# A change to a kernel

A Trainium2 kernel in Tile for eight cores. Each change is traced through the code before it is run; then its result is given, and at the end why.

## The inputs

From the reference program:

~~~python
kernel_name = 'mk_seq_preln_d1_jaxref_r8_66da82'
_drawn_inputs = setup_float32
def setup_float32(seed: int=0):
    np.random.seed(seed)
    _w = jnp.asarray
    def _L0_attn_setup():
        import jax, jax.numpy as jnp
        import numpy as np
        key = jax.random.key(0)
        ks = jax.random.split(key, 6)
        Bsz, S, H, N = (4, 512, 128, 32)
        return {'x': jax.random.normal(ks[0], (Bsz, S, H), jnp.float32), 'A': jax.random.normal(ks[1], (N, N), jnp.float32) * 0.01, 'Bm': jax.random.normal(ks[2], (N, N), jnp.float32) * 0.01, 'C': jax.random.normal(ks[3], (H, N), jnp.float32) * 0.01, 'D': jnp.full((H,), 0.01, jnp.float32), 'W_in': jax.random.normal(ks[4], (N, H), jnp.float32) / np.sqrt(H).astype(np.float32), 'b_in': jnp.zeros((N,), jnp.float32)}
    _L0_attn_in = _L0_attn_setup()
    def _L0_ffn_setup():
        import jax, jax.numpy as jnp
        import numpy as np
        D_MODEL = 128
        NUM_EXPERTS = 8
        HIDDEN = 512
        TOP_K = 2
        key = jax.random.key(0)
        ks = jax.random.split(key, 6)
        x = jax.random.normal(ks[0], (2, 128, D_MODEL), dtype=jnp.float32)
        gate_w = jax.random.normal(ks[1], (NUM_EXPERTS, D_MODEL), dtype=jnp.float32) * (1.0 / np.sqrt(D_MODEL))
        w1 = jax.random.normal(ks[2], (NUM_EXPERTS, HIDDEN, D_MODEL), dtype=jnp.float32) * (1.0 / np.sqrt(D_MODEL))
        b1 = jax.random.normal(ks[3], (NUM_EXPERTS, HIDDEN), dtype=jnp.float32) * 0.01
        w2 = jax.random.normal(ks[4], (NUM_EXPERTS, D_MODEL, HIDDEN), dtype=jnp.float32) * (1.0 / np.sqrt(HIDDEN))
        b2 = jax.random.normal(ks[5], (NUM_EXPERTS, D_MODEL), dtype=jnp.float32) * 0.01
        return {'x': x, 'gate_w': gate_w, 'w1': w1, 'b1': b1, 'w2': w2, 'b2': b2}
    _L0_ffn_in = _L0_ffn_setup()
    _d = {'L0_attn_x': _L0_attn_in['x'], 'L0_attn_A': _L0_attn_in['A'], 'L0_attn_Bm': _L0_attn_in['Bm'], 'L0_attn_C': _L0_attn_in['C'], 'L0_attn_D': _L0_attn_in['D'], 'L0_attn_W_in': _L0_attn_in['W_in'], 'L0_attn_b_in': _L0_attn_in['b_in'], 'L0_ffn_gate_w': _L0_ffn_in['gate_w'], 'L0_ffn_w1': _L0_ffn_in['w1'], 'L0_ffn_b1': _L0_ffn_in['b1'], 'L0_ffn_w2': _L0_ffn_in['w2'], 'L0_ffn_b2': _L0_ffn_in['b2']}
    _x0 = _d['L0_attn_x']
    _d['L0_attn_x'] = jax.random.normal(jax.random.fold_in(jax.random.key(0), 1), (16, 256, 128), dtype=_x0.dtype)
    del _x0
    return _d
def setup_float32(seed=0):
    import zlib
    import numpy as np
    out = dict(_drawn_inputs(seed))
    spreads = {'L0_attn_D': (0.009999999776482582, 0.6), 'L0_attn_b_in': (0.0, 0.8)}
    factors = {'L0_attn_A': 8.0,
     'L0_attn_Bm': 3.528,
     'L0_attn_C': 3.329,
     'L0_attn_W_in': 3.179,
     'L0_ffn_b1': 8.0,
     'L0_ffn_b2': 8.0}
    for name, (base, spread) in spreads.items():
        noise = np.random.default_rng([zlib.crc32(name.encode()), seed]).standard_normal(out[name].shape)
        drawn = base * np.exp(spread * noise) if base else spread * noise
        out[name] = jnp.asarray(drawn.astype(out[name].dtype))
    for name, factor in factors.items():
        out[name] = (out[name] * factor).astype(out[name].dtype)
    return out
def setup_inputs():
    return {k: jnp.asarray(v).astype(jnp.bfloat16) for k, v in setup_float32(0).items()}
~~~

## The kernel

This version passes the check below.

~~~python
import math
import concourse.bass as bass
from concourse import mybir
from concourse.masks import make_identity
from concourse.libnrt import (
    PhysicalAddress,
    get_dma_mask_from_physical,
    logical_to_physical_core_id,
)
CORES = ("core_a", "core_b", "hbm")
BF = mybir.dt.bfloat16
F32 = mybir.dt.float32
ACTF = mybir.ActivationFunctionType
ALU = mybir.AluOpType
POOL = mybir.EngineType.Pool
ORDERED = {mybir.EngineType.PE, mybir.EngineType.Activation, mybir.EngineType.DVE, mybir.EngineType.Pool}
EPS = 1e-5
def input_shard_spec():
    return {"L0_attn_x": (CORES, None, None)}
def kernel(tc, ins, outs):
    nc = tc.nc
    V, S, T, G = nc.vector, nc.scalar, nc.tensor, nc.gpsimd
    x_in = ins["L0_attn_x"]
    out = outs[0]
    x_view = x_in.rearrange("s (c j) d -> (s c) j d", j=4)
    out_view = out.rearrange("(r s) (c j) d -> (s c) r j d", s=2, j=4)
    groups = [list(range(8))]
    with (
        tc.tile_pool(name="const", bufs=1) as cp,
        tc.tile_pool(name="work", bufs=1) as wp,
        tc.tile_pool(name="hs", bufs=3) as hp,
        tc.tile_pool(name="ps", bufs=1, space=bass.MemoryType.PSUM) as pp,
    ):
        x = cp.tile([128, 4, 128], BF, name="x")
        XR = cp.tile([128, 512], BF, name="XR")
        W1T = cp.tile([128, 8, 512], BF, name="W1T")
        W2T = cp.tile([128, 4, 8, 128], BF, name="W2T")
        PA = cp.tile([32, 32], BF, name="PA")
        wi = cp.tile([32, 128], BF, name="wi")
        wic = cp.tile([128, 128], BF, name="wic")
        bm = cp.tile([32, 32], BF, name="bm")
        bi = cp.tile([32, 1], BF, name="bi")
        bip = cp.tile([128, 1], BF, name="bip")
        rmb = cp.tile([128, 1], BF, name="rmb")
        cn = cp.tile([128, 128], BF, name="cn")
        gn = cp.tile([128, 128], BF, name="gn")
        b1n = cp.tile([32, 128], BF, name="b1n")
        b2d = cp.tile([128, 4, 128], BF, name="b2d")
        nc.sync.dma_start(out=PA[:], in_=ins["L0_attn_A"][:, :])
        nc.scalar.dma_start(out=x[:], in_=x_view)
        nc.sync.dma_start(out=wi[:], in_=ins["L0_attn_W_in"][:, :])
        nc.sync.dma_start_transpose(out=XR[:], in_=x_in.rearrange("s t d -> (s t) d"))
        nc.sync.dma_start(out=bi[:], in_=ins["L0_attn_b_in"][:].unsqueeze(1))
        w1v = ins["L0_ffn_w1"].rearrange("e h d -> (e h) d")
        w2v = ins["L0_ffn_w2"].rearrange("e d h -> (e d) h")
        for a, b in ((0, 2), (2, 5), (5, 8)):
            nc.sync.dma_start_transpose(
                out=W1T[:, a:b, :].rearrange("d e h -> d (e h)"), in_=w1v[512 * a : 512 * b, :]
            )
            nc.sync.dma_start_transpose(
                out=W2T[:, :, a:b, :].rearrange("p c e d -> p c (e d)"), in_=w2v[128 * a : 128 * b, :]
            )
        def ps_s(shape, dt=F32, name="s"):
            return pp.tile(shape, dt, name=name, tag="s", bufs=2)
        def ps_h(shape, dt=F32, name="hh"):
            return pp.tile(shape, dt, name=name, tag="h", bufs=4)
        warm = cp.tile([128, 1], F32, name="warm")
        epst = cp.tile([128, 1], F32, name="epst")
        euler = cp.tile([128, 4], F32, name="euler")
        def powers(n, name):
            return cp.tile([128, n, 32], BF, name=name)
        TW = powers(8, "TW")
        TR = powers(5, "TR")
        TS = powers(6, "TS")
        TQ = powers(8, "TQ")
        TV = powers(4, "TV")
        PB = powers(8, "PB")
        PX = powers(5, "PX")
        PR = powers(5, "PR")
        T8 = powers(4, "T8")
        ones = cp.tile([128, 128], BF, name="ones")
        sel = cp.tile([128, 128], BF, name="sel")
        cen = cp.tile([128, 128], BF, name="cen")
        gc = cp.tile([128, 2, 8], BF, name="gc")
        ident = cp.tile([128, 128], BF, name="ident")
        pieces = (slice(0, 2), slice(2, 4))
        parts = [(0, (1, 8)), (1, (1, 3)), (1, (3, 7)), (1, (7, 8))]
        recv = [cp.tile([128, r1 - r0, 2, 128], BF, name="recv%d" % i) for i, (_, (r0, r1)) in enumerate(parts)]
        bmT = cp.tile([128, 32], BF, name="bmT")
        bmT4 = cp.tile([128, 4, 32], BF, name="bmT4")
        gT = cp.tile([128, 8], BF, name="gT")
        CT = cp.tile([128, 136], BF, name="CT")
        BD = cp.tile([128, 4, 136], BF, name="BD")
        b1T = cp.tile([128, 8, 4], F32, name="b1T")
        bB = cp.tile([128, 1], F32, name="bB")
        U = cp.tile([128, 4, 32], BF, name="U")
        UT = cp.tile([128, 2, 64], BF, name="UT")
        QP = cp.tile([128, 4, 4, 32], BF, name="QP")
        QD = cp.tile([128, 7, 32], BF, name="QD")
        E = cp.tile([128, 2, 64], BF, name="E")
        cwb = cp.tile([128, 128], BF, name="cwb")
        XRv = XR[:].rearrange("d (sc j) -> d j sc", j=4)
        P1 = PA[:]
        order = tc.manual_schedule(engines=ORDERED)
        order.__enter__()
        G.dma_start(out=bm[:], in_=ins["L0_attn_Bm"][:, :])
        make_identity(nc, ident[:])
        V.memset(warm[:], 1.0)
        V.memset(ones[:], 1.0)
        for t in (TW, PX, PB, T8, TR, bmT, wic, rmb, epst, cn, gn, sel):
            V.memset(t[:], EPS if t is epst else 0.0)
        V.memset(sel[32:33, :], 1.0)
        G.memset(bip[:], 0.0)
        for dst in (TW[0:32, 4, :], PB[0:32, 0, :]):
            G.tensor_copy(out=dst, in_=ident[0:32, 0:32])
        G.dma_start(out=cn[:, 0:32], in_=ins["L0_attn_C"][:, :])
        G.dma_start(out=cn[:, 32:33], in_=ins["L0_attn_D"][:].unsqueeze(1))
        S.activation(out=warm[:], in_=warm[:], func=ACTF.Sqrt)
        S.dma_start(out=gn[0:8, :], in_=ins["L0_ffn_gate_w"][:, :])
        def fill(n, w=4, alloc=ps_h):
            p = alloc([128, 128 * w], name="fill")
            for _ in range(n):
                T.matmul(
                    p[:].rearrange("a (w b) -> a w b", w=w), ones[:],
                    ones[:].unsqueeze(1).to_broadcast([128, w, 128]), start=True, stop=True,
                )
        def step(parts):
            ps = []
            for dst, lhsT, rhs, n, eng in parts:
                p = ps_h([lhsT.shape[-1], n, 32], name="pw")
                T.matmul(p[:], lhsT, rhs, start=True, stop=True)
                ps.append(p)
            def evict(i):
                dst, _, _, _, eng = parts[i]
                if eng is S:
                    S.copy(out=dst, in_=ps[i][0:32])
                else:
                    V.tensor_copy(out=dst, in_=ps[i][0:32])
            return evict
        st1 = wp.tile([128, 4, 6], F32, name="st1")
        mv1 = wp.tile([128, 4, 2], F32, name="mv1")
        rs1 = wp.tile([128, 4], F32, name="rs1")
        wjunk = wp.tile([32, 128], F32, name="wjunk")
        rmean = wp.tile([32, 1], F32, name="rmean")
        Vp = wp.tile([128, 32], BF, name="Vp")
        yl = [pp.tile([128, 2, 136], F32, name="yl", tag="y", bufs=2) for _ in range(2)]
        def four(t, i):
            return t[:, i : i + 4, :].rearrange("m j n -> m (j n)")
        def warmup(n):
            for _ in range(n):
                T.matmul(yl[1][:, 0, 0:128], ones[:], ones[:], start=True, stop=True)
        V.transpose(out=TW[0:32, 3, :], in_=P1)
        for t in (TS, TQ, TV, PR):
            V.memset(t[:], 0.0)
        T_ = TW[0:32]
        warmup(17)
        ev = step([(PX[0:32, 0:1], T_[:, 3, :], PA[:].unsqueeze(1), 1, S), (T_[:, 2:3], P1, T_[:, 3:4], 1, V)])
        warmup(3)
        ev(0)
        ev(1)
        ev = step([
            (PB[0:32, 1:2], four(TW, 2), PX[:, 0:1], 1, S), (TW[0:32, 0:2], four(PX, 0), TW[:, 2:4], 2, S),
        ])
        T.matmul(yl[0][:, :, 0:128], ident[:], x[:, 0:2, :], start=True, stop=False)
        warmup(2)
        V.bn_stats(out=st1[:, 0, :], in_=x[:, 0, :])
        ev(0)
        ev(1)
        S.activation(out=wjunk[:], in_=wi[:], func=ACTF.Copy, scale=-1.0 / 128.0, accum_out=rmean[:])
        V.transpose(out=bmT[0:32, :], in_=bm[:])
        V.tensor_copy(out=wic[0:32, :], in_=wi[:])
        V.bn_stats(out=st1[:, 1, :], in_=x[:, 1, :])
        G.tensor_copy(out=TR[0:32, 0, :], in_=TW[0:32, 3, :])
        G.tensor_scalar(out=cen[:], in0=ident[:], scalar1=-1.0 / 128.0, scalar2=None, op0=ALU.add)
        G.tensor_copy(out=TS[0:32, 0, :], in_=TW[0:32, 3, :])
        ev = step([
            (PB[0:32, 2:3], four(TW, 0), PB[:, 1:2], 1, S), (T8[0:32, 0:1], four(PB, 1), TW[:, 0:1], 1, S),
        ])
        vps = ps_s([128, 32])
        T.matmul(vps[:], wic[:], bmT[:], start=True, stop=False)
        warmup(3)
        V.bn_stats(out=st1[:, 2, :], in_=x[:, 2, :])
        V.tensor_copy(out=rmb[0:32, :], in_=rmean[:])
        ev(0)
        ev(1)
        V.bn_stats(out=st1[:, 3, :], in_=x[:, 3, :])
        for j in range(4):
            V.bn_aggr(out=mv1[:, j, :], in_=st1[:, j, :])
        ev = step([
            (PB[0:32, 3:5], four(T8, 0), PB[:, 1:3], 2, V), (TR[0:32, 1:2], four(PB, 2), T8[:, 0:1], 1, S),
        ])
        T.matmul(vps[:], rmb[:].to_broadcast([128, 128]), bmT[:], start=False, stop=True)
        gps = ps_h([128, 8])
        T.matmul(gps[:], gn[:], ident[:, 0:8], start=True, stop=True)
        ev(1)
        ev(0)
        S.activation(out=rs1[:], in_=mv1[:, :, 1], func=ACTF.Sqrt, bias=epst[:], scale=1.0)
        V.tensor_copy(out=Vp[:], in_=vps[:])
        S.copy(out=gT[:], in_=gps[:])
        warmup(2)
        T.matmul(yl[1][:, :, 0:128], ident[:], x[:, 2:4, :], start=True, stop=False)
        ev = step([
            (PX[0:32, 1:2], four(TR, 1), PB[:, 4:5], 1, S), (TS[0:32, 1:3], four(PB, 4), TR[:, 0:2], 2, V),
        ])
        wps = ps_s([128, 4, 32])
        for j in range(4):
            T.matmul(wps[:, j, :], XRv[:, j, :], Vp[:], start=True, stop=True)
        gcb = ps_h([128, 8])
        T.matmul(gcb[:], cen[:], gT[:], start=True, stop=True)
        qps = ps_h([128, 4, 32])
        T.matmul(qps[:], TW[:, 1:5, :].rearrange("m j n -> m (j n)"), PB[:, 0:4, :], start=True, stop=True)
        ev(0)
        V.reciprocal(out=rs1[:], in_=rs1[:])
        ev(1)
        V.tensor_tensor(out=U[:], in0=wps[:], in1=rs1[:].unsqueeze(2).to_broadcast([128, 4, 32]), op=ALU.mult)
        G.tensor_copy(out=bmT4[:], in_=bmT[:].unsqueeze(1).to_broadcast([128, 4, 32]))
        G.tensor_copy(out=TQ[0:32, 0, :], in_=TW[0:32, 3, :])
        G.tensor_copy(out=PR[0:32, 0, :], in_=ident[0:32, 0:32])
        G.memset(E[:], 0.0)
        G.memset(QD[:, 4:7], 0.0)
        G.tensor_copy(out=bip[0:32, :], in_=bi[:])
        G.tensor_copy(out=TQ[0:32, 1, :], in_=TS[0:32, 1, :])
        G.memset(b2d[:], 0.0)
        G.memset(cwb[:], 0.0)
        G.memset(euler[:], math.e)
        p6 = [ps_h([128, 3, 32]), ps_h([128, 40])]
        T.matmul(p6[0][:], four(PX, 1), TS[:, 0:3], start=True, stop=True)
        T.matmul(p6[1][:, 0:32], four(TS, 2), PX[:, 1, :], start=True, stop=True)
        bbp = ps_s([128, 1])
        T.matmul(bbp[:], bmT4[:].rearrange("p j n -> p (j n)"), bip[:], start=True, stop=True)
        cps = ps_h([128, 128], BF)
        T.transpose(out=cps[:], in_=cn[:], identity=ident[:])
        tps = ps_s([128, 128], BF)
        T.transpose(out=tps[:], in_=U[:].rearrange("p j n -> p (j n)"), identity=ident[:])
        def qp_ev(i):
            S.copy(
                out=QP[:, 2 * i : 2 * i + 2], in_=qps[:, 2 * i : 2 * i + 2, :].unsqueeze(2).to_broadcast([128, 2, 4, 32])
            )
        qp_ev(0)
        V.tensor_copy(out=gc[:, 0, :], in_=gcb[:])
        V.tensor_copy(out=bB[:], in_=bbp[:])
        V.tensor_copy(out=TQ[0:32, 2:5, :], in_=p6[0][0:32])
        V.tensor_tensor(out=gc[:, 1, :], in0=gcb[:], in1=gc[:, 0, :], op=ALU.subtract)
        S.copy(out=PR[0:32, 1, :], in_=p6[1][0:32, 0:32])
        qp_ev(1)
        S.copy(out=CT[:, 0:128], in_=cps[:])
        V.tensor_scalar(
            out=UT[:].rearrange("k s c -> k (s c)"), in0=tps[:], scalar1=bB[:], scalar2=None, op0=ALU.add
        )
        p7 = ps_h([128, 5, 32])
        T.matmul(p7[:, 4, :], four(TQ, 4), PR[:, 1, :], start=True, stop=True)
        T.matmul(p7[:, 0:4, :], four(PR, 1), TQ[:, 0:4, :], start=True, stop=True)
        S.copy(out=PR[0:32, 2, :], in_=p7[0:32, 4, :])
        S.copy(out=TV[0:32], in_=p7[0:32, 0:4, :])
        cgp = ps_s([128, 8])
        for i in range(2):
            T.matmul(cgp[:], cn[:], gc[:, i, :], start=i == 0, stop=i == 1)
        S.copy(out=CT[:, 128:136], in_=cgp[:])
        sp1 = [ps_s([128, 64]), ps_h([128, 64])]
        for sq in range(2):
            for k in range(4):
                T.matmul(
                    sp1[sq][:, k:64], QP[:, k].rearrange("p q n -> p (q n)"), UT[:, sq, 0 : 64 - k],
                    start=k == 0, stop=k == 3,
                )
        G.dma_start(out=b1n[:], in_=ins["L0_ffn_b1"].rearrange("e (hc p) -> (e hc) p", p=128))
        for j in range(4):
            G.dma_start(out=b2d[8 * j : 8 * j + 8, j, :], in_=ins["L0_ffn_b2"][:, :])
        for q in range(4):
            for sq, eng in ((0, V.tensor_copy), (1, S.copy)):
                eng(out=E[32 * q : 32 * q + 32, sq, 4 * q : 64], in_=sp1[sq][32 * q : 32 * q + 32, 0 : 64 - 4 * q])
        dps = ps_h([128, 4, 32])
        T.matmul(dps[:, 0:3, :], four(TQ, 0), PR[:, 0:3], start=True, stop=True)
        T.matmul(dps[:, 3, :], four(TV, 0), PR[:, 2, :], start=True, stop=True)
        V.tensor_copy(out=QD[:, 0:4], in_=dps[:])
        gps_ = []
        for q in range(2):
            gp = ps_h([128, 2, 136])
            for jj in range(2):
                j = 2 * q + jj
                T.matmul(
                    gp[:, jj, :], four(TW, 4 - j), CT[:],
                    start=True, stop=True,
                )
            gps_.append(gp)
        S.copy(out=BD[:, 0:2, :], in_=gps_[0][:])
        V.tensor_copy(out=BD[:, 2:4, :], in_=gps_[1][:])
        sp2 = ps_s([128, 2, 64])
        for m in range(4):
            T.matmul(
                sp2[:, :, 16 * m + 1 : 64], four(QD, m), E[:, :, 0 : 63 - 16 * m], start=m == 0, stop=m == 3
            )
        V.tensor_tensor(out=UT[0:32, :, 1:64], in0=sp2[0:32, :, 1:64], in1=UT[0:32, :, 1:64], op=ALU.add)
        for h in range(2):
            for jj in range(2):
                for i in range(2):
                    T.matmul(yl[h][:, jj, 128:136], XRv[:, 2 * h + jj, :], gc[:, i, :], start=False, stop=False)
            T.matmul(
                yl[h][:], sel[:], CT[:].unsqueeze(1).to_broadcast([128, 2, 136]), start=False, stop=False,
            )
            T.matmul(
                yl[h][:], UT[:].rearrange("k s c -> k (s c)"), BD[:, 2 * h : 2 * h + 2, :],
                start=False, stop=True,
            )
        b1p = ps_h([128, 32], BF)
        T.transpose(out=b1p[:], in_=b1n[:], identity=ident[0:32, 0:32])
        fill(14, 1)
        st2 = wp.tile([128, 4, 6], F32, name="st2")
        mv2 = wp.tile([128, 4, 2], F32, name="mv2")
        rs2 = wp.tile([128, 4], F32, name="rs2")
        xn = [wp.tile([128, 128], BF, name="xn%d" % j) for j in range(4)]
        XN = wp.tile([128, 4, 128], BF, name="XN")
        def stats(h):
            for jj in range(2):
                V.bn_stats(out=st2[:, 2 * h + jj, :], in_=yl[h][:, jj, 0:128])
        def aggr(j0, j1):
            for j in range(j0, j1):
                V.bn_aggr(out=mv2[:, j, :], in_=st2[:, j, :])
        def root(h):
            hs_ = slice(2 * h, 2 * h + 2)
            S.activation(out=rs2[:, hs_], in_=mv2[:, hs_, 1], func=ACTF.Sqrt, bias=epst[:], scale=1.0)
        def recip(h):
            hs_ = slice(2 * h, 2 * h + 2)
            V.reciprocal(out=rs2[:, hs_], in_=rs2[:, hs_])
        def norm(j):
            V.tensor_scalar(
                out=xn[j][:], in0=yl[j // 2][:, j % 2, 0:128], scalar1=mv2[:, j, 0:1],
                scalar2=rs2[:, j : j + 1], op0=ALU.subtract, op1=ALU.mult,
            )
        nb2 = wp.tile([128, 4], F32, name="nb2")
        def shift(j):
            V.scalar_tensor_tensor(
                out=nb2[:, j : j + 1], in0=mv2[:, j, 0:1], scalar=-1.0, in1=rs2[:, j : j + 1],
                op0=ALU.mult, op1=ALU.mult,
            )
        def norm_act(j):
            S.activation(
                out=xn[j][:], in_=acc[:, j, :], func=ACTF.Identity, bias=nb2[:, j : j + 1], scale=rs2[:, j : j + 1]
            )
        def turn(h):
            tp2 = ps_s([128, 2, 128], BF)
            for jj in range(2):
                T.transpose(out=tp2[:, jj, :], in_=xn[2 * h + jj][:], identity=ident[:])
            return tp2
        def put(h, tp2):
            V.tensor_copy(out=XN[:, 2 * h : 2 * h + 2, :], in_=tp2[:])
        acl = wp.tile([128, 4, 136], F32, name="acl")
        acc, logit = acl[:, :, 0:128], acl[:, :, 128:136]
        stats(0)
        aggr(0, 1)
        aggr(1, 2)
        root(0)
        S.copy(out=acl[:, 0:2, :], in_=yl[0][:])
        stats(1)
        S.copy(out=acl[:, 2:4, :], in_=yl[1][:])
        recip(0)
        aggr(2, 4)
        root(1)
        shift(1)
        norm(0)
        norm_act(1)
        recip(1)
        shift(3)
        norm(2)
        norm_act(3)
        S.copy(out=b1T[:].rearrange("p e c -> p (e c)"), in_=b1p[:])
        tp = turn(0)
        fill(4, 1)
        put(0, tp)
        m8 = wp.tile([128, 4, 8], F32, name="m8")
        is1 = wp.tile([128, 4, 8], F32, name="is1")
        is2 = wp.tile([128, 4, 8], F32, name="is2")
        dl = wp.tile([128, 4], F32, name="dl")
        p1 = wp.tile([128, 4], F32, name="p1")
        p2 = wp.tile([128, 4], F32, name="p2")
        cw = wp.tile([128, 4, 8], F32, name="cw")
        def wide(v):
            return v.unsqueeze(2).to_broadcast([128, 4, 8])
        def gate_a():
            for j in range(4):
                V.max(out=m8[:, j, :], in_=logit[:, j, :])
            V.tensor_tensor(out=dl[:], in0=m8[:, :, 1], in1=m8[:, :, 0], op=ALU.subtract)
        def gate_b():
            V.tensor_tensor(out=dl[:], in0=dl[:], in1=rs2[:], op=ALU.mult)
            G.tensor_tensor(out=p2[:], in0=euler[:], in1=dl[:], op=ALU.pow)
        def gate_m(k, dst):
            V.tensor_tensor(
                out=dst[:], in0=logit, in1=m8[:, :, k : k + 1].to_broadcast([128, 4, 8]), op=ALU.is_ge
            )
        def gate_c():
            V.tensor_scalar(out=p1[:], in0=p2[:], scalar1=1.0, scalar2=None, op0=ALU.add)
            gate_m(0, is1)
        def gate_d():
            V.reciprocal(out=p1[:], in_=p1[:])
            gate_m(1, is2)
        def gate_e():
            V.tensor_tensor(out=p2[:], in0=p2[:], in1=p1[:], op=ALU.mult)
            V.tensor_tensor(out=is1[:], in0=is1[:], in1=wide(p1[:]), op=ALU.mult)
            V.tensor_tensor(out=is2[:], in0=is2[:], in1=wide(p2[:]), op=ALU.mult)
            V.tensor_tensor(out=cw[:], in0=is1[:], in1=is2[:], op=ALU.max)
            G.tensor_copy(out=cwb[:, 0:32], in_=cw[:].rearrange("p j e -> p (j e)"))
        cT = wp.tile([128, 128], BF, name="cT")
        def b2_a():
            ctp = pp.tile([128, 128], BF, name="ctp", tag="y", bufs=2)
            T.transpose(out=ctp[:], in_=cwb[:], identity=ident[:])
            V.tensor_copy(out=cT[:], in_=ctp[:])
        def b2_b():
            b2p = pp.tile([128, 4, 128], F32, name="b2p", tag="y", bufs=2)
            T.matmul(b2p[:], cT[:], b2d[:], start=True, stop=True)
            V.tensor_tensor(out=acc, in0=b2p[:], in1=acc, op=ALU.add)
        ob = [cp.tile([128, p.stop - p.start, 128], BF, name="ob%d" % i) for i, p in enumerate(pieces)]
        place = {j: (i, j - p.start) for i, p in enumerate(pieces) for j in range(p.start, p.stop)}
        def ps_y(shape, dt=F32, name="yy"):
            return pp.tile(shape, dt, name=name, tag="y", bufs=2)
        def up_mm(e, js, banks=None, after={}):
            n = len(js)
            hs = hp.tile([128, 4, 128 * n], BF, name="hs", tag="hs%d" % n, bufs=4 if n == 2 else 3)
            h = []
            for hc, bank in enumerate(banks or (ps_h, ps_h, ps_h, ps_y)):
                h.append(bank([128, 128 * n], name="h"))
                T.matmul(
                    h[hc][:], W1T[:, e, 128 * hc : 128 * hc + 128], XN[:, js[0] : js[-1] + 1, :], start=True, stop=True,
                )
                if hc in after:
                    after[hc]()
            return hs, h
        def up_ev(e, hs, h, hc, eng):
            bias = b1T[:, e, hc : hc + 1]
            if eng is S:
                S.activation(out=hs[:, hc, :], in_=h[hc][:], func=ACTF.Relu, bias=bias)
            else:
                V.tensor_scalar(out=hs[:, hc, :], in0=h[hc][:], scalar1=bias, scalar2=0.0, op0=ALU.add, op1=ALU.max)
        def up(e, js, dve=3, banks=None):
            hs, h = up_mm(e, js, banks)
            for hc in range(4):
                up_ev(e, hs, h, hc, V if hc == dve else S)
            return hs
        def down_mm(e, js, hs, base=0, bank=ps_s):
            o = bank([128, len(js), 128], name="o")
            for jj, j in enumerate(js):
                for hc in range(4):
                    T.matmul(
                        o[:, jj, :], hs[:, hc, 128 * (j - base) : 128 * (j - base) + 128], W2T[:, hc, e, :],
                        start=hc == 0, stop=hc == 3,
                    )
            return o
        def down_ev(e, js, o):
            for jj, j in enumerate(js):
                i, k = place[j]
                V.scalar_tensor_tensor(
                    out=ob[i][:, k, :] if e == 7 else acc[:, j, :], in0=o[:, jj, :],
                    scalar=cw[:, j, e : e + 1], in1=acc[:, j, :], op0=ALU.mult, op1=ALU.add,
                )
        def down_last(e, js, hs, base):
            o = [ps_h([128, 1, 128], name="ol") for _ in js]
            for hc in (0, 1, 3, 2):
                for jj, j in enumerate(js):
                    T.matmul(
                        o[jj][:, 0, :], hs[:, hc, 128 * (j - base) : 128 * (j - base) + 128], W2T[:, hc, e, :],
                        start=hc == 0, stop=hc == 2,
                    )
            for jj, j in enumerate(js):
                down_ev(e, [j], o[jj])
        def down(e, js, hs, base=0):
            down_ev(e, js, down_mm(e, js, hs, base))
        lo, hi, al = [0, 1], [2, 3], [0, 1, 2, 3]
        gate_a()
        h0l, t0l = up_mm(0, lo, [ps_h] * 4, {0: lambda: put(1, turn(1))})
        gate_b()
        h0h, t0h = up_mm(0, hi, [ps_y, ps_y, ps_s, ps_s])
        for hc in range(3):
            up_ev(0, h0l, t0l, hc, S)
        up_ev(0, h0l, t0l, 3, V)
        up_ev(0, h0h, t0h, 0, S)
        up_ev(0, h0h, t0h, 1, V)
        up_ev(0, h0h, t0h, 2, S)
        up_ev(0, h0h, t0h, 3, V)
        h1, t1 = up_mm(1, al, [ps_h] * 4)
        for hc in (0, 1, 3):
            up_ev(1, h1, t1, hc, S)
        gate_c()
        gate_d()
        gate_e()
        up_ev(1, h1, t1, 2, V)
        def first():
            o = [down_mm(0, lo, h0l), down_mm(0, hi, h0h, 2)]
            down_ev(0, lo, o[0])
            down_ev(0, hi, o[1])
        h2, t2 = up_mm(2, al, [ps_y, ps_h, ps_h, ps_h], {0: first})
        for hc in range(4):
            up_ev(2, h2, t2, hc, V if hc == 3 else S)
        down_ev(1, al, down_mm(1, al, h1, bank=ps_y))
        b2_a()
        h3 = up(3, al, banks=[ps_h, ps_h, ps_h, ps_s])
        down(2, al, h2)
        b2_b()
        pid = nc.sync.partition_id()
        with tc.collective(replica_groups=groups, shared_outs=[r[:] for r in recv], sems=4) as cc:
            def send(hf):
                js = pieces[hf]
                for arm in tc.SwitchCoreId([POOL]):
                    rank = arm.logical % 8
                    base = arm.logical - rank
                    phys = [
                        logical_to_physical_core_id(base + r, arm.node_id_4, trn_type="TRN2")
                        for r in range(8)
                    ]
                    for i, (piece, (r0, r1)) in enumerate(parts):
                        if piece != hf:
                            continue
                        if rank == 0:
                            cc.wait_entry_barrier(synchronizes=[recv[i][:]])
                            inc = sum(
                                get_dma_mask_from_physical(phys[r], phys[0]).bit_count() for r in range(r0, r1)
                            )
                            cc.wait_inc(cc.sems[i], inc, acquire=[recv[i][:]])
                        elif r0 <= rank < r1:
                            pa = PhysicalAddress.from_phys(phys[0], node_id=arm.node_id_4)
                            cc.remote_dma(
                                recv[i][:, rank - r0], ob[hf][:], remote_sem=cc.sems[i],
                                pid=pa.pnc, routing_id=pa.rid,
                                dma_engine_mask=get_dma_mask_from_physical(phys[rank], phys[0]),
                            )
                with tc.If(pid == 0):
                    nc.sync.dma_start(out=out_view[:, 0, js, :], in_=ob[hf][:])
                    for i, (piece, (r0, r1)) in enumerate(parts):
                        if piece == hf:
                            nc.sync.dma_start(out=out_view[:, r0:r1, js, :], in_=recv[i][:])
            prev = (3, al, h3)
            for e in (4,):
                hs = up(e, al)
                down(*prev)
                prev = (e, al, hs)
            h5l = up(5, lo)
            down(*prev)
            h6l = up(6, lo)
            down(5, lo, h5l)
            h7l = up(7, lo)
            down(6, lo, h6l)
            h5h = up(5, hi)
            down(7, lo, h7l)
            order.__exit__(None, None, None)
            send(0)
            order = tc.manual_schedule(engines=ORDERED)
            order.__enter__()
            h6h = up(6, hi)
            down(5, hi, h5h, 2)
            h7h = up(7, hi)
            down(6, hi, h6h, 2)
            down_last(7, hi, h7h, 2)
            order.__exit__(None, None, None)
            send(1)
~~~

## The check

Each version is built for the chip and then run in the instruction-level simulator with its race detector on. The run must end, and the outputs must be finite and agree with the reference within bounds. A version can fail by a data race, a semaphore race, a deadlock, NaN or inf, wrong values, a read of memory that it has not written, or a refusal by the build. The simulator fills memory that was never written with NaN and refuses most reads of bytes that still belong to an earlier tile. Tile gives a tile its slot at its first write; tiles of one tag take their slots in the order in which the code first writes them, while other ready work may be reordered; a deadlock over slots is found when the kernel is built.

## Change 1, to the kernel above

~~~diff
--- before.py
+++ after.py
@@ -153,7 +153,7 @@
         for t in (TS, TQ, TV, PR):
             V.memset(t[:], 0.0)
         T_ = TW[0:32]
-        warmup(17)
+        warmup(15)
         ev = step([(PX[0:32, 0:1], T_[:, 3, :], PA[:].unsqueeze(1), 1, S), (T_[:, 2:3], P1, T_[:, 3:4], 1, V)])
         warmup(3)
         ev(0)
@@ -207,6 +207,8 @@
             T.matmul(wps[:, j, :], XRv[:, j, :], Vp[:], start=True, stop=True)
         gcb = ps_h([128, 8])
         T.matmul(gcb[:], cen[:], gT[:], start=True, stop=True)
+        bbp = ps_s([128, 1])
+        T.matmul(bbp[:], bmT4[:].rearrange("p j n -> p (j n)"), bip[:], start=True, stop=True)
         qps = ps_h([128, 4, 32])
         T.matmul(qps[:], TW[:, 1:5, :].rearrange("m j n -> m (j n)"), PB[:, 0:4, :], start=True, stop=True)
         ev(0)
@@ -226,10 +228,6 @@
         p6 = [ps_h([128, 3, 32]), ps_h([128, 40])]
         T.matmul(p6[0][:], four(PX, 1), TS[:, 0:3], start=True, stop=True)
         T.matmul(p6[1][:, 0:32], four(TS, 2), PX[:, 1, :], start=True, stop=True)
-        bbp = ps_s([128, 1])
-        T.matmul(bbp[:], bmT4[:].rearrange("p j n -> p (j n)"), bip[:], start=True, stop=True)
-        cps = ps_h([128, 128], BF)
-        T.transpose(out=cps[:], in_=cn[:], identity=ident[:])
         tps = ps_s([128, 128], BF)
         T.transpose(out=tps[:], in_=U[:].rearrange("p j n -> p (j n)"), identity=ident[:])
         def qp_ev(i):
@@ -237,13 +235,12 @@
                 out=QP[:, 2 * i : 2 * i + 2], in_=qps[:, 2 * i : 2 * i + 2, :].unsqueeze(2).to_broadcast([128, 2, 4, 32])
             )
         qp_ev(0)
+        V.tensor_copy(out=bB[:], in_=bbp[:])
         V.tensor_copy(out=gc[:, 0, :], in_=gcb[:])
-        V.tensor_copy(out=bB[:], in_=bbp[:])
+        V.tensor_tensor(out=gc[:, 1, :], in0=gcb[:], in1=gc[:, 0, :], op=ALU.subtract)
         V.tensor_copy(out=TQ[0:32, 2:5, :], in_=p6[0][0:32])
-        V.tensor_tensor(out=gc[:, 1, :], in0=gcb[:], in1=gc[:, 0, :], op=ALU.subtract)
         S.copy(out=PR[0:32, 1, :], in_=p6[1][0:32, 0:32])
         qp_ev(1)
-        S.copy(out=CT[:, 0:128], in_=cps[:])
         V.tensor_scalar(
             out=UT[:].rearrange("k s c -> k (s c)"), in0=tps[:], scalar1=bB[:], scalar2=None, op0=ALU.add
         )
@@ -252,9 +249,12 @@
         T.matmul(p7[:, 0:4, :], four(PR, 1), TQ[:, 0:4, :], start=True, stop=True)
         S.copy(out=PR[0:32, 2, :], in_=p7[0:32, 4, :])
         S.copy(out=TV[0:32], in_=p7[0:32, 0:4, :])
+        cps = ps_h([128, 128], BF)
+        T.transpose(out=cps[:], in_=cn[:], identity=ident[:])
         cgp = ps_s([128, 8])
         for i in range(2):
             T.matmul(cgp[:], cn[:], gc[:, i, :], start=i == 0, stop=i == 1)
+        S.copy(out=CT[:, 0:128], in_=cps[:])
         S.copy(out=CT[:, 128:136], in_=cgp[:])
         sp1 = [ps_s([128, 64]), ps_h([128, 64])]
         for sq in range(2):
@@ -284,7 +284,7 @@
                 )
             gps_.append(gp)
         S.copy(out=BD[:, 0:2, :], in_=gps_[0][:])
-        V.tensor_copy(out=BD[:, 2:4, :], in_=gps_[1][:])
+        S.copy(out=BD[:, 2:4, :], in_=gps_[1][:])
         sp2 = ps_s([128, 2, 64])
         for m in range(4):
             T.matmul(
~~~

### Trace

1. Hunks, in the diff's order.
   - `warmup(17)` becomes `warmup(15)`: the count of filler matmuls into `yl[1]`.
   - `bbp = ps_s([128, 1])` and its matmul move up, between the `gcb` matmul and the `qps` allocation. Tag "s"; reads `bmT4` and `bip`.
   - The old `bbp` and `cps` blocks after `p6` go.
   - The vector copies are reordered: `bB`, `gc[:, 0]`, `gc[:, 1]`, `TQ[0:32, 2:5]`.
   - `cps` (tag "h") and its transpose move after the `TV` copy; the `CT[:, 0:128]` copy moves after the `cgp` matmuls.
   - `BD[:, 2:4]` is evicted by Scalar instead of Vector.

2. Warmup. Each filler is `start=True, stop=True` on `yl[1][:, 0, 0:128]`. The real use opens with `T.matmul(yl[1][:, :, 0:128], ident[:], x[:, 2:4, :], start=True, stop=False)`, which overwrites. 15 or 17 fillers leave the same data, since `ones` is set by `V.memset(ones[:], 1.0)`.

3. Who writes the operands of the moved `bbp` matmul? The new order of lines is: `gcb` matmul; `T.matmul(bbp[:], bmT4[:].rearrange(...), bip[:], ...)`; `qps` matmul; `ev(0)`; `V.reciprocal`; `ev(1)`; the `U` product; and only then `G.tensor_copy(out=bmT4[:], in_=bmT[:]...)`. The declaration `bmT4 = cp.tile([128, 4, 32], BF, name="bmT4")` writes nothing. The zeroing loop names `TW, PX, PB, T8, TR, bmT, wic, rmb, epst, cn, gn, sel`: `bmT` is there, `bmT4` is not. The second loop names `TS, TQ, TV, PR`. No DMA targets `bmT4`. Its sole writer is that later Pool copy.

4. Could the tracker make the matmul wait for the Pool copy? Dependencies follow the traced access order. With the read traced first, the pair is a write-after-read: the copy would wait for the matmul, the reverse of what is needed. `order = tc.manual_schedule(engines=ORDERED)` also covers PE and Pool, and nothing printed puts the copy first. So the matmul reads all 128 columns of `bmT4`, 256 bytes in each partition, before any write. This is a read of unwritten memory on every schedule.

5. The other operand, `bip`. `G.memset(bip[:], 0.0)` comes early, so its bytes are defined, but `G.tensor_copy(out=bip[0:32, :], in_=bi[:])` is also below the matmul. The matmul would use zeros in place of `b_in`, which the inputs draw with spread 0.8. That would be a second, value fault, hidden behind the first.

6. How would the fault spread if the read were let through? Filled NaN in `bmT4` times the zeros of `bip` gives NaN in `bbp`, then `bB`, then `UT` through `scalar1=bB[:]`, then both `yl` tiles. The unwritten read is met at the matmul, ahead of that.

7. Tag "s", two slots: `vps`, `wps`, `bbp`, `tps`, `cgp`, `sp1[0]`. `bbp` takes the slot of `vps`, whose reader `V.tensor_copy(out=Vp[:], in_=vps[:])` is earlier. `tps` takes that of `wps`, read by the `U` product above it. `cgp` follows `bbp`, read by the `bB` copy, and `sp1[0]` follows `tps`, read by the `UT` operation. No cycle arises.

8. Tag "h", four slots: `gcb`, `qps`, `p6[0]`, `p6[1]`, then `p7`, `cps`, `sp1[1]`, `dps`. `gcb` is last read by the `gc[:, 1]` subtract, which is above `p7`. `qps` is last read in `qp_ev(1)`, also above. `p6[0]` is last read by the `TQ[0:32, 2:5]` copy and `p6[1]` by the `PR` copy; both precede. This order closes without a hang.

9. Remaining moves. `gc[:, 1]` still follows `gc[:, 0]` on Vector. Both `CT` copies come before the `gps_` matmuls that read `CT`. Scalar may read PSUM and write SBUF, so `S.copy(out=BD[:, 2:4, :], ...)` is legal, and both `BD` halves are written before the `yl` matmuls.

10. Weighing. The slots, the reordered copies and the engine swap hold. The hoisted matmul does not: it reads `bmT4` before its only writer, on every schedule, so this is met first. The stale `bip` stands behind it, and NaN would be the downstream form of the same fault. The forecast is a failure as a read of never-written memory at the `bbp` matmul.

Verdict before the run: it reads memory that it has not written, or goes out of bounds (chance of passing: 3 in 100).

### Result

The version read memory that it had not written, or went out of bounds.

~~~text
concourse.bass_interp.WorkerFailure: Worker process crashed during simulation: 1 (exit code 1), 2 (exit code 1), 3 (exit code 1), 4 (exit code 1), 5 (exit code 1), 6 (exit code 1), 7 (exit code 1), 8 (exit code 1)
Worker 1 raised RuntimeError: Attempt to read data for sbuf tensor bmT4_154 (id: 43) accessed memory that's uninitialized
(The other workers' errors are in this exception's `raised`, and on stderr.)
~~~

## Trying a fix

Step 3 found this fault: tensor `bmT4_154` (id 43) is `bmT4`, reported uninitialized by worker 1. Step 5's `bip` slip shares the hoist. The repair must trace both Pool copies before the hoisted `bbp` matmul, which keeps its new place.

~~~diff
--- before.py
+++ after.py
@@ -208,4 +208,6 @@
         gcb = ps_h([128, 8])
         T.matmul(gcb[:], cen[:], gT[:], start=True, stop=True)
+        G.tensor_copy(out=bmT4[:], in_=bmT[:].unsqueeze(1).to_broadcast([128, 4, 32]))
+        G.tensor_copy(out=bip[0:32, :], in_=bi[:])
         bbp = ps_s([128, 1])
         T.matmul(bbp[:], bmT4[:].rearrange("p j n -> p (j n)"), bip[:], start=True, stop=True)
@@ -216,10 +218,8 @@
         ev(1)
         V.tensor_tensor(out=U[:], in0=wps[:], in1=rs1[:].unsqueeze(2).to_broadcast([128, 4, 32]), op=ALU.mult)
-        G.tensor_copy(out=bmT4[:], in_=bmT[:].unsqueeze(1).to_broadcast([128, 4, 32]))
         G.tensor_copy(out=TQ[0:32, 0, :], in_=TW[0:32, 3, :])
         G.tensor_copy(out=PR[0:32, 0, :], in_=ident[0:32, 0:32])
         G.memset(E[:], 0.0)
         G.memset(QD[:, 4:7], 0.0)
-        G.tensor_copy(out=bip[0:32, :], in_=bi[:])
         G.tensor_copy(out=TQ[0:32, 1, :], in_=TS[0:32, 1, :])
         G.memset(b2d[:], 0.0)
~~~

Both copies are now traced before the matmul, so it waits for full `bmT4` and the real bias. Their sources are ready earlier: `bmT` is zeroed and transposed on Vector, and `bi` comes from a DMA. Neither copy waits for TensorE, so no cycle is added, and the orders of tags "s" and "h" stay as the change left them. The remaining risk is a second fault hidden behind the first, which looks small. Chance of passing: 94 in 100.

The patched version passed the check.

The pass confirms that the program is right with both Pool copies traced ahead of the hoisted matmul; the patched version was not run on a chip. The patch cures the fault and keeps all of the change. No run tested the `bip` move alone. "Neither copy waits for TensorE" holds only directly: the `bmT` transpose follows a Vector eviction of an earlier matmul. By the code, the two copies would serve as well above `gcb = ps_h([128, 8])`.

## Why change 1 failed

Dependencies come from access history in traced order, so a read written above its only writer gets no wait on it. That rule comes from the tracking of accesses, the order from the code. Before the change, both Pool copies stood above the `bbp` matmul, which protected it.

A chip would be harmed (not run): by the code's order the bias product is formed from leftover SBUF bytes and a zero `bip`, so `bB` is wrong.

The trace in hindsight. The forecast was right. Step 3 decided it, with step 4 ruling out a wait on the later copy. Recounted, 4 × 32 bf16 columns are 128 columns and 256 bytes in each partition, as step 4 says. The tile orders of steps 7 and 8 agree with the code and with the pass of the patched version. The result settles the uninitialized read. The value fault of step 5 stayed hidden behind it and was never run alone; the patched version moves both copies together. The NaN path of step 6 was not run.

To carry over. When a matmul is hoisted, find for each operand the line that writes it and check that this line still stands above the new place, including a late copy that replaces an early zero fill.
